# A change to a kernel

A Trainium2 kernel in raw Bass. Each change is traced through the code before it is run; then its result is given, and at the end why.

## The inputs

From the reference program:

~~~python
kernel_name = 'mk_macaron_d1_jaxref_r4_8f3172'
~~~

The reference program's inputs, by name, type and shape:

~~~text
L0_attn_x: float32 [2, 1024, 512]
L0_attn_w_qkv: float32 [1536, 512]
L0_attn_w_out: float32 [512, 512]
L0_attn_b_out: float32 [512]
L0_ffn_gate_up_proj: float32 [8, 704, 512]
L0_ffn_down_proj: float32 [8, 512, 352]
L0_ffn_router_w: float32 [8, 512]
~~~

## The kernel

This version passes the check below. Parts that the changes do not touch are left out, as marked.

~~~python
from contextlib import ExitStack, contextmanager
import concourse.bass as bass
from concourse import mybir
ALU = mybir.AluOpType
ACT = mybir.ActivationFunctionType
AX = mybir.AxisListType
F32 = mybir.dt.float32
F32R = mybir.dt.float32r
P = 128
BANK = 512
class Count:
    def __init__(self, seq, per_seq, credit=0):
        self.base, self.per_seq, self.n = seq * per_seq + credit, per_seq, 0
    def next(self, k=1):
        self.n += k
        return self.base + self.n
    def now(self):
        return self.base + self.n
    def ago(self, k):
        return self.base + (self.n - k)
@contextmanager
def looped(i, times, per_turn):
    before = [(c, c.base, c.n) for c in per_turn]
# ... lines 24 to 29 left out
def macaron_block(nc, x, w_gu, w_dn, w_router, w_qk, w_v, w_out, b_out, expert_rows, key_blocks, out):
    D = x.shape[1]
    KC = D // P
    SEQS = 2
    TOK = x.shape[0] // SEQS
    TT = TOK // P
    HALVES = TOK // BANK
    TPH = TT // HALVES
    NE = w_router.shape[2]
    PAIRS = w_dn.shape[0]
    TILES = 2 * PAIRS
    HEADS, DH = 16, 32
    HG = P // DH
    GROUPS = HEADS // HG
    STACK = 3 * DH
    SCALE = float(DH) ** -0.5
    EPS = 1e-5
# ... lines 47 to 53 stand in the diff
    GU = 2 * TILES * HALVES
    DN = 2 * PAIRS * TT + TT
    ST = GROUPS * HALVES * TT * 2
    STEPS = GROUPS * HALVES * TT
    STEP_LINKS = 3 * (7 + TT) + 2 * 9 + GROUPS * 2 * HALVES + HEADS * 2 + GROUPS * HALVES * 2 + 2
    assert AUX % 2 == 0 and DN % 2 == 0
    with ExitStack() as ctx:
        def sb(where, name, shape, dt=F32):
            return where.enter_context(nc.sbuf_tensor(name, shape, dt))
        def sem(name):
            return ctx.enter_context(nc.semaphore(name))
        x_sb = sb(ctx, "x_sb", [P, TT, D])
        hT_hi = sb(ctx, "hT_hi", [P, KC, TOK], F32R)
        hT_lo = sb(ctx, "hT_lo", [P, KC, TOK], F32R)
        ident = sb(ctx, "ident", [P, P])
        router_raw = sb(ctx, "router_raw", [P, KC, NE])
        router = sb(ctx, "router", [P, KC, 2 * NE], F32R)
        stats = sb(ctx, "stats", [P, TT, 6])
        moments = sb(ctx, "moments", [P, 5, TT])
        ln = sb(ctx, "ln", [P, 6, TT])
        block_rows = sb(ctx, "block_rows", [P, TT, P], F32R)
        head_rows = sb(ctx, "head_rows", [P, P], F32R)
        in_head = sb(ctx, "in_head", [P, HG, 1])
# ... lines 77 to 82 stand in the diff
            dn_lo = sb(moe, "dn_lo", [P, 4, D], F32R)
            silu = sb(moe, "silu", [P, 2, BANK])
            scaled = sb(moe, "scaled", [P, 2, BANK])
            acts = sb(moe, "acts", [P, 2, BANK])
            gu_raw = sb(moe, "gu_raw", [P, 2, 2 * KC * P])
            gu_hi = sb(moe, "gu_hi", [P, 2, 2 * KC * P], F32R)
            gu_lo = sb(moe, "gu_lo", [P, 2, 2 * KC * P], F32R)
            h_sb = sb(moe, "h_sb", [P, 2, D])
# ... lines 91 to 93 left out
            sel_all = sb(moe, "sel_all", [2 * NE, TILES, P])
            sel = sb(moe, "sel", [2 * NE, 2, P], F32R)
            logits_lo = sb(moe, "logits_lo", [P, TT, NE])
            logits = sb(moe, "logits", [P, TT, NE])
            top = sb(moe, "top", [P, TT, 1])
            shifted = sb(moe, "shifted", [P, TT, NE])
            expd = sb(moe, "expd", [P, TT, NE])
            beats = sb(moe, "beats", [P, NE, TT, NE])
            rank = sb(moe, "rank", [P, TT, NE])
            picked = sb(moe, "picked", [P, TT, NE])
            total = sb(moe, "total", [P, TT, 1])
# ... lines 105 to 111 stand in the diff
                qst.append(sb(att, f"qst{slot}", [P, HG, TOK], F32R))
                kst.append(sb(att, f"kst{slot}", [P, HG, TOK], F32R))
            probsT = sb(att, "probsT", [P, 2, HG, BANK])
            block_out = sb(att, "block_out", [P, TT, BANK])
            v_sb = sb(att, "v_sb", [P, TT, D])
# ... lines 117 to 135 left out
            w_hi = sb(att, "w_hi", [P, BANK], F32R)
            w_lo = sb(att, "w_lo", [P, BANK], F32R)
            term = sb(att, "term", [P, 2, BANK])
            acc = sb(att, "acc", [P, BANK])
# ... lines 140 to 146 stand in the diff
        head_in = [sem(f"head_in{h}") for h in range(HG)]
# ... lines 148 to 153 stand in the diff
        attn_w_hi, qk_w_hi = sem("attn_w_hi"), sem("qk_w_hi")
        probs_ready = sem("probs_ready")
        v_drained = sem("v_drained")
        ones_in_stack, beta_ready = sem("ones_in_stack"), sem("beta_ready")
        beta_zero = sem("beta_zero")
        out_copied = sem("out_copied")
        dve_step = sem("dve_step")
        var_ready, ln_ready, shifted_ready = sem("var_ready"), sem("ln_ready"), sem("shifted_ready")
        combine_ready, router_ready = sem("combine_ready"), sem("router_ready")
        aux_drained = sem("aux_drained")
        acts_done = sem("acts_done")
        act_hi_done, act_ready = sem("act_hi_done"), sem("act_ready")
        gu_lo_done, dn_lo_done = sem("gu_lo_done"), sem("dn_lo_done")
        attn_w_lo, qk_w_lo = sem("attn_w_lo"), sem("qk_w_lo")
        dn_drained = sem("dn_drained")
        below_ready, max_ready = sem("below_ready"), sem("max_ready")
        inv_ready = sem("inv_ready")
        sums_drained = sem("sums_drained")
        w_ready, outT_ready = sem("w_ready"), sem("outT_ready")
        aux_full, gate_full, up_full, dn_full = sem("aux_full"), sem("gate_full"), sem("up_full"), sem("dn_full")
        scores_full, out_full, v_full = sem("scores_full"), sem("out_full"), sem("v_full")
        probs_used = sem("probs_used")
        x_rows = x.rearrange("(s t p) d -> s p t d", s=SEQS, p=P)
# ... lines 177 to 183 stand in the diff
        FIRST_STEP = 3
        def queue_bank(k):
            if MOE_AUX + TT <= k < MOE_AUX + TT + ATT_AUX:
                return gu_ps[:, 2 + k % 4, :] if k % 4 < 2 else aux_ps[:, k % 4 - 2, :]
# ... lines 188 to 197 left out
        def attention_steps():
            steps = [[[], [], []] for _ in range(STEPS + 1)]
            for g in range(GROUPS):
                at = g * HALVES * TT
# ... lines 202 to 235 left out
        STACKED = GROUPS - 1
        HEAD_DMAS = 16 * 3 * 2
        def first_slot(part, lo, n):
            return (part * 2 + lo) * HALVES + n
# ... lines 240 to 255 stand in the diff
                            for s in range(2):
                                sp.wait_ge(gu_hi_done, hi_c.next())
                                sp.wait_ge(gu_lo_done, lo_c.next())
                                sp.dma_start(gu_raw[:, s, :], w_gu[i * 2 + s]).then_inc(gu_in[s], 16)
# ... lines 260 to 268 stand in the diff
                sp.dma_start(gu_raw[:].rearrange("p a d -> p (a d)"), w_v).then_inc(attn_w_in, 16)
                before_units = drained_c.next(MOE_AUX + TT)
                for g in range(GROUPS):
                    if g == 0:
                        sp.wait_ge(aux_drained, before_units)
                        sp.dma_start(first_out[:, 0, :], b_out.partition_broadcast(P)).then_inc(bias_in, 16)
                    else:
                        sp.wait_ge(aux_drained, before_units + (NUMBER[("proj", g - 1) + PROJ[-1]] + 1))
                    sp.dma_start(qk_raw[:].rearrange("p a c f -> p (a c f)"), w_qk[g]).then_inc(qk_w_in, 16)
                    if g == 1:
                        for h in range(HG):
                            for part in range(2):
                                for r in range(3):
                                    at = first_slot(part, r == 2 - part, 0)
# ... lines 283 to 285 left out
                    for k, (part, n) in enumerate(PROJ if g else []):
                        sp.wait_ge(aux_drained, before_units + (NUMBER[("proj", g, part, n)] + 1))
                        for r in range(3):
                            src = qkT_lo if r == 2 - part else qkT_hi
                            for h in range(HG):
                                sp.dma_start((kst if part else qst)[g % 2][r * DH:(r + 1) * DH, h, n * BANK:(n + 1) * BANK].bitcast(F32),
                                             src[h * DH:(h + 1) * DH, k % 2, :].bitcast(F32)).then_inc(stack_in[k], 16)
                sp.dma_start(wo_raw[:].rearrange("p c d -> p (c d)"), w_out).then_inc(attn_w_in, 16)
# ... lines 294 to 304 stand in the diff
            nc.gpsimd.memset(one_col[:], 0.0).then_inc(ident_zero, 1)
            pool.wait_ge(ident_zero, 2)
# ... lines 307 to 312 stand in the diff
                pool.wait_ge(bias_in, seq * 16 + 16)
                pool.wait_ge(aux_drained, drained_c.now())
                for t in range(TT):
                    nc.gpsimd.tensor_tensor(x_sb[:, t, :], x_sb[:, t, :], first_out[:, 0, :], ALU.add).then_inc(bias_added, 1)
                first = drained_c.now()
                for half in range(GROUPS * HALVES):
                    last = half == GROUPS * HALVES - 1
                    for j in range(1, TT):
                        pool.wait_ge(aux_drained, first + (NUMBER[("block", half, j)] + 1))
                        if half or j > 1:
                            pool.wait_ge(terms_added, seq * (GROUPS * HALVES * (TT - 1)) + (half * (TT - 1) + j - 1))
                        nc.gpsimd.tensor_tensor(acc[:], acc[:], term[:, j % 2, :], ALU.add).then_inc(terms_added, 1)
                    if not last:
                        pool.wait_ge(terms_added, seq * (GROUPS * HALVES * (TT - 1)) + (half + 1) * (TT - 1))
                        pool.wait_ge(inv_ready, seq * (GROUPS * HALVES - 1) + (half + 1))
                        if half == 0:
# ... lines 329 to 334 stand in the diff
            act.sem_inc(silu_ready, 2)
            act.sem_inc(gu_hi_done, 2)
            act.sem_inc(dn_hi_done, 1)
            act.sem_inc(probs_ready, 1)
            act.sem_inc(v_drained, 2)
            act.sem_inc(out_copied, 1)
            with act.Fori(0, SEQS) as seq:
                var_c, ln_c = Count(seq, 3), Count(seq, 3)
                full_c = Count(seq, AUX)
                drained_c = Count(seq, AUX, 2)
                shifted_c = Count(seq, 2)
                gin_c = [Count(seq, 2 * PAIRS), Count(seq, 2 * PAIRS)]
# ... lines 347 to 375 stand in the diff
                            act.wait_ge(acts_done, freed_c.next())
                            nc.scalar.activation(silu[:, n, :], gu_ps[:, n, :], ACT.Silu).then_inc(silu_ready, 1)
# ... lines 378 to 389 stand in the diff
                    pair(1, True, first=True)
                    per = {gin_c[0]: 2, gin_c[1]: 2, din_c: 2, gate_c: 4 * HALVES, up_c: 4 * HALVES,
                           freed_c: 4 * HALVES, dn_c: 2 * TT}
                    with act.Fori(0, LOOP_PAIRS) as i:
                        with looped(i, LOOP_PAIRS, per):
                            for k in range(2):
                                dn_c.next(TT)
                                pair(i * 2 + 2 + k, True, s0=2 * k)
                    dn_c.next(TT)
                    pair(PAIRS - 1, False)
                    act.wait_ge(up_full, up_c.now())
                    if split_v:
# ... lines 402 to 410 stand in the diff
                        nc.scalar.activation(kst[slot][STACK:STACK + 2 * TT, h, :].rearrange("r (j k) -> r j k", k=P),
                                             key_rows[STACK:STACK + 2 * TT, :].unsqueeze(2).to_broadcast([2 * TT, TT, P]),
                                             ACT.Copy).then_inc(ones_in_stack, 1)
                def split_qk(g):
                    act.wait_ge(qk_w_in, qin_c.next() * 16)
                    nc.scalar.activation(qk_hi[:], qk_raw[:], ACT.Copy).then_inc(qk_w_hi, 1)
                split_qk(0)
                act.wait_ge(aux_drained, drained_c.now())
# ... lines 419 to 441 left out
                for step, places in enumerate(attention_steps()):
# ... lines 443 to 459 left out
                    if step == WO_STEP:
                        act.wait_ge(attn_w_in, seq * 32 + 32)
                        for quarter in stack_in:
                            act.wait_ge(quarter, (seq + 1) * (STACKED * UNIT_DMAS))
# ... lines 464 to 470 stand in the diff
            v = nc.vector
            dve.sem_inc(aux_drained, 2)
            dve.sem_inc(acts_done, 2)
            dve.sem_inc(gu_lo_done, 2)
            dve.sem_inc(dn_lo_done, 1)
            dve.sem_inc(dn_drained, 2)
            dve.sem_inc(sums_drained, 1)
            dve.wait_ge(consts_done, 2)
            for j in range(TT):
                ins = v.tensor_copy(block_rows[:, j, :].rearrange("p (h d) -> p h d", d=DH),
# ... lines 481 to 491 left out
            with dve.Fori(0, SEQS) as seq:
                step_c = Count(seq, STEP_LINKS)
                full_c, drained_c = Count(seq, AUX), Count(seq, AUX, 2)
                std_c, exp_c = Count(seq, 3), Count(seq, 2)
                silu_c, up_c = Count(seq, GU, 2), Count(seq, GU)
                acts_c, act_hi_c = Count(seq, GU, 2), Count(seq, GU)
                ghi_c, dhi_c = Count(seq, 2 * TILES, 2), Count(seq, 2 * PAIRS, 1)
                dn_c = Count(seq, DN)
                qhi_c = Count(seq, GROUPS)
                def link(ins):
                    ins.then_inc(dve_step, 1)
                    dve.wait_ge(dve_step, step_c.next())
                def aux_unit():
                    bank = queue_bank(full_c.n)
# ... lines 506 to 515 stand in the diff
                    v.tensor_scalar(moments[:, 3, :], moments[:, 2, :], 1.0 / D, EPS, ALU.mult, ALU.add)
# ... lines 517 to 522 stand in the diff
                    link(v.scalar_tensor_tensor(out=ln[:, 3, :], in0=ln[:, 3, :], scalar=-0.5, in1=ln[:, 0, :],
                                                op0=ALU.mult, op1=ALU.mult))
                    link(v.scalar_tensor_tensor(out=ln[:, 4, :], in0=ln[:, 3, :], scalar=1.5, in1=ln[:, 2, :],
                                                op0=ALU.add, op1=ALU.mult))
                    v.scalar_tensor_tensor(out=ln[:, 5, :], in0=moments[:, 0, :], scalar=-0.5, in1=ln[:, 4, :],
                                           op0=ALU.mult, op1=ALU.mult).then_inc(ln_ready, 1)
                    for t in range(TT):
                        cols = slice(t * P, (t + 1) * P)
                        ps = aux_unit().rearrange("p (c q) -> p c q", c=KC)
# ... lines 532 to 537 stand in the diff
                    v.tensor_tensor(logits[:], ps[:, :, 0:NE], logits_lo[:], ALU.add).then_inc(aux_drained, 1)
                    dve.wait_ge(aux_drained, drained_c.now())
                    link(v.tensor_reduce(top[:], logits[:], AX.X, ALU.max))
                    v.tensor_tensor(shifted[:], logits[:], top[:].to_broadcast([P, TT, NE]),
                                    ALU.subtract).then_inc(shifted_ready, 1)
                    for e in range(NE):
                        for cols, op in ((slice(0, e + 1), ALU.is_gt), (slice(e + 1, NE), ALU.is_ge)):
                            k = cols.stop - cols.start
                            if k:
                                ins = v.tensor_tensor(beats[:, e, :, cols], logits[:, :, e:e + 1].to_broadcast([P, TT, k]),
# ... lines 548 to 562 left out
                def split_gu(s):
                    dve.wait_ge(gu_hi_done, ghi_c.next())
                    v.tensor_tensor(gu_lo[:, s, :], gu_raw[:, s, :], gu_hi[:, s, :].bitcast(F32),
                                    ALU.subtract).then_inc(gu_lo_done, 1)
                def evacuate(s0, split_next):
# ... lines 568 to 570 left out
                    for s in range(2):
                        for n in range(HALVES):
                            cols = slice(n * BANK, (n + 1) * BANK)
# ... lines 574 to 576 left out
                            dve.wait_ge(up_full, up_c.next())
                            dve.wait_ge(aux_drained, drained_c.now())
                            v.tensor_tensor(acts[:, n, :], scaled[:, n, :], gu_ps[:, 2 + n, :],
                                            ALU.mult).then_inc(acts_done, 1)
                            dve.wait_ge(acts_done, acts_c.next())
                            v.tensor_copy(act_hi[:, s0 + s, cols], acts[:, n, :]).then_inc(act_hi_done, 1)
                            dve.wait_ge(act_hi_done, act_hi_c.next())
                            v.tensor_tensor(act_lo[:, s0 + s, cols], acts[:, n, :],
# ... lines 585 to 604 stand in the diff
                        with looped(i, LOOP_PAIRS, per):
                            evacuate(0, True)
                            add_down()
                            evacuate(2, True)
# ... lines 609 to 620 stand in the diff
                    dve.wait_ge(qk_w_hi, qhi_c.next())
                    v.tensor_tensor(qk_lo[:], qk_raw[:], qk_hi[:].bitcast(F32), ALU.subtract).then_inc(qk_w_lo, 1)
                split_qk()
                def proj_unit(g, part, n):
                    k = PROJ.index((part, n))
                    if g:
                        hi, lo = qkT_hi[:, k % 2, :], qkT_lo[:, k % 2, :]
                    else:
                        hi, lo = block_out[:, first_slot(part, 0, n), :].bitcast(F32R), block_out[:, first_slot(part, 1, n), :]
# ... lines 630 to 656 left out
                def weights(half):
                    n = half % HALVES
                    dve.wait_ge(probs_used, seq * STEPS + (2 + (half + 1) * TT))
                    if half:
                        dve.wait_ge(terms_added, seq * (GROUPS * HALVES * (TT - 1)) + (half * (TT - 1) - 1))
                    v.tensor_tensor(term[:, 0, :], dn_ps[:, 1, :], betaT[:, n * BANK:(n + 1) * BANK],
                                    ALU.mult).then_inc(sums_drained, 1)
                    dve.wait_ge(sums_drained, seq * (GROUPS * HALVES) + (half + 2))
                    link(v.tensor_copy(w_hi[:], term[:, 0, :]))
                    v.tensor_tensor(w_lo[:], term[:, 0, :], w_hi[:].bitcast(F32), ALU.subtract).then_inc(w_ready, 1)
# ... lines 667 to 680 left out
                def split_out(src, half):
                    g, n = divmod(half, HALVES)
                    cols = slice(n * BANK, (n + 1) * BANK)
# ... lines 684 to 706 left out
                for step, places in enumerate(attention_steps()):
# ... lines 708 to 719 left out
                    for place in range(3):
                        for u in places[place]:
# ... lines 722 to 725 left out
                            elif u[0] == "beta":
                                v.tensor_copy(betaT[:, u[2] * BANK:(u[2] + 1) * BANK], aux_unit()).then_inc(aux_drained, 1)
                            else:
                                finish_unit(u)
                        if place == 1 and step and step % TT == 0:
                            weights(step // TT - 1)
# ... lines 732 to 737 stand in the diff
                    if t == 2:
                        finish(GROUPS * HALVES - 1)
# ... lines 740 to 746 stand in the diff
        @block.tensor
        def _(pe):
            def product(ps, lhs, rhs, last=None):
                parts = [(c, a, b) for a, b in ((0, 0), (0, 1), (1, 0)) for c in range(KC)]
                for n, (c, a, b) in enumerate(parts):
                    mm = pe.matmul(ps, lhs(c, a), rhs(c, b), start=n == 0, stop=n == len(parts) - 1)
                return mm
            pe.sem_inc(probs_used, 2)
            pe.wait_ge(consts_done, 2)
            pe.wait_ge(router_ready, 5)
            with pe.Fori(0, SEQS) as seq:
                h_c = Count(seq, 3 * TT)
                aux_c = Count(seq, AUX)
                gate_c, up_c = Count(seq, GU), Count(seq, GU)
                ghi_c, glo_c = Count(seq, 2 * TILES, 2), Count(seq, 2 * TILES, 2)
                dhi_c, dlo_c = Count(seq, 2 * PAIRS, 1), Count(seq, 2 * PAIRS, 1)
                act_c = Count(seq, GU)
                dn_c = Count(seq, DN)
# ... lines 765 to 768 left out
                def aux_bank():
                    k = aux_c.n
                    aux_c.next()
                    pe.wait_ge(aux_drained, aux_c.ago(2) if MOE_AUX + TT <= k < MOE_AUX + TT + ATT_AUX else aux_c.now())
                    return queue_bank(k)
                def drained(unit):
# ... lines 775 to 805 stand in the diff
                    pe.wait_ge(dn_lo_done, dlo_c.next())
                    for t in range(TT):
                        cols = slice(t * P, (t + 1) * P)
                        at = dn_c.n % 2
                        pe.wait_ge(dn_drained, dn_c.next())
                        parts = [(s, a, b) for a, b in ((0, 0), (0, 1), (1, 0)) for s in (s0, s0 + 1)]
                        for n, (s, a, b) in enumerate(parts):
# ... lines 813 to 843 stand in the diff
                    pe.wait_ge(combine_ready, cw_c.next())
                    for n in range(HALVES):
                        ps = aux_bank()
                        for q in range(TPH):
                            mm = pe.transpose(ps[0:2 * NE, q * P:(q + 1) * P],
                                              combine_s[:, n * TPH + q, :].bitcast(F32), ident[:])
# ... lines 850 to 856 stand in the diff
                def w512(c, lo):
                    w = (gu_lo if lo else gu_hi)[:].rearrange("p a (b d) -> p (a b) d", d=D)
                    return w[:, c, :]
                pe.wait_ge(silu_ready, gate_c.now() + 2)
                def v_tile(t):
                    pe.wait_ge(v_drained, seq * TT + (t + 1))
                    product(gu_ps[:, t % 2, :], lambda c, lo: hT(lo, c, slice(t * P, (t + 1) * P)), w512).then_inc(v_full, 1)
# ... lines 864 to 870 left out
                def a_unit(g, u):
                    if u[0] == "scores":
# ... lines 873 to 879 left out
                        mm = pe.matmul(ps, qst[g % 2][0:STACK, h, qt * P:(qt + 1) * P],
                                       kst[g % 2][0:STACK, h, kh * BANK:(kh + 1) * BANK], start=True, stop=True)
                    else:
# ... lines 883 to 886 left out
                        for c in range(TPH):
                            mm = pe.transpose(ps[0:2 * TT, c * P:(c + 1) * P],
                                              neg_max_s[:, n * TPH + c, :, :].rearrange("p j b -> p (j b)").bitcast(F32), ident[:])
                    mm.then_inc(aux_full, 1)
                def beta_unit(g, n):
# ... lines 892 to 894 left out
                    for c in range(TPH):
                        mm = pe.transpose(ps[:, c * P:(c + 1) * P],
# ... lines 897 to 907 left out
                def probs_v(step):
# ... lines 909 to 913 left out
                    for h in range(HG):
                        mm = pe.matmul(dn_ps[h * DH:(h + 1) * DH, 0, :], v_sb[:, kt, g * P + h * DH:g * P + (h + 1) * DH],
                                       probsT[:, step % 2, h, :], start=True, stop=True, tile_position=(0, h * DH))
                    mm.then_inc(out_full, 1)
                def roinv_sums(step):
# ... lines 919 to 921 left out
                    for h in range(HG):
                        mm = pe.matmul(dn_ps[h * DH:(h + 1) * DH, 1, :], one_col[:, DH - 1 - kt:2 * DH - 1 - kt],
# ... lines 924 to 978 left out
def kernel(L0_attn_x, L0_attn_w_qkv, L0_attn_w_out, L0_attn_b_out, L0_ffn_gate_up_proj, L0_ffn_down_proj,
# ... lines 980 to 986 left out
    D = shape[-1]
    KC = D // P
    E, H2, _ = L0_ffn_gate_up_proj.shape
    H = H2 // 2
    TILES = E * H // P
# ... lines 992 to 995 left out
    router = own(np.asarray(L0_ffn_router_w).T.reshape(KC, P, E).transpose(1, 0, 2))
# ... lines 997 to 1002 left out
    expert_rows = np.tile(np.equal(np.arange(E)[:, None], rows[None, :]), (2, 1)).astype(np.float32)
# ... lines 1004 to 1014 left out
~~~

## The check

Each version is built for the chip and then run in the instruction-level simulator with its race detector on. The run must end, and the outputs must be finite and agree with the reference within bounds. A version can fail by a data race, a semaphore race, a deadlock, NaN or inf, wrong values, a read of memory that it has not written, or a refusal by the build. The simulator fills memory that was never written with NaN and refuses most reads of bytes that still belong to an earlier tile.

## Change 1, to the kernel above

~~~diff
--- before.py
+++ after.py
@@ -47,7 +47,7 @@
     LOOP_PAIRS = (PAIRS - 3) // 2
     assert TILES * P == expert_rows.shape[1] and PAIRS == 3 + 2 * LOOP_PAIRS and HALVES == 2
     A_UNITS = HG * (TT * HALVES + HALVES)
-    MOE_AUX = TT + 1 + HALVES + TILES * HALVES
+    MOE_AUX = TT + HALVES + 1 + HALVES + TILES * HALVES
     FINISH = GROUPS * HALVES * (1 + TT)
     ATT_AUX = GROUPS * (2 * HALVES + A_UNITS + HALVES) + FINISH
     AUX = 2 * MOE_AUX + TT + ATT_AUX
@@ -77,6 +77,7 @@
         one_col = sb(ctx, "one_col", [P, 2 * DH - 1])
         key_rows = sb(ctx, "key_rows", [P, TT])
         inv_sum = sb(ctx, "inv_sum", [P, BANK])
+        table_out = sb(ctx, "table_out", [P, 1])
         with ExitStack() as moe:
             dn_raw = sb(moe, "dn_raw", [P, 2, D])
             dn_hi = sb(moe, "dn_hi", [P, 4, D], F32R)
@@ -105,7 +106,10 @@
             inv_total = sb(moe, "inv_total", [P, TT, 1])
             combine = sb(moe, "combine", [P, TT, NE])
             combine_s = sb(moe, "combine_s", [P, TT, 2 * NE], F32R)
+            with ExitStack() as under_combineT:
+                logitsT_sb = sb(under_combineT, "logitsT_sb", [2 * NE, TOK])
             combineT = sb(moe, "combineT", [2 * NE, TOK], F32R)
+            x_first = sb(moe, "x_first", [P, TT, D])
         with ExitStack() as att:
             qst, kst = [], []
             for slot in range(2):
@@ -140,7 +144,9 @@
         gu_ps = ctx.enter_context(nc.psum_tensor("gu_ps", [P, 4, BANK], F32))
         aux_ps = ctx.enter_context(nc.psum_tensor("aux_ps", [P, 2, BANK], F32))
         dn_ps = ctx.enter_context(nc.psum_tensor("dn_ps", [P, 2, BANK], F32))
-        x_in, x_out, const_in, bias_in = sem("x_in"), sem("x_out"), sem("const_in"), sem("bias_in")
+        x_in = [sem(f"x_in{n}") for n in range(HALVES)]
+        x_out = [sem(f"x_out{n}") for n in range(HALVES)]
+        const_in, bias_in = sem("const_in"), sem("bias_in")
         gu_in = [sem("gu_in0"), sem("gu_in1")]
         dn_in, sel_in, attn_w_in, qk_w_in = sem("dn_in"), sem("sel_in"), sem("attn_w_in"), sem("qk_w_in")
         stack_in = [sem(f"stack_in{k}") for k in range(2 * HALVES)]
@@ -148,6 +154,7 @@
         ident_zero, consts_done = sem("ident_zero"), sem("consts_done")
         bias_added, terms_added = sem("bias_added"), sem("terms_added")
         mean_ready = sem("mean_ready")
+        x_free = sem("x_free")
         std_ready, h_ready, exp_ready = sem("std_ready"), sem("h_ready"), sem("exp_ready")
         silu_ready = sem("silu_ready")
         gu_hi_done, dn_hi_done = sem("gu_hi_done"), sem("dn_hi_done")
@@ -177,7 +184,7 @@
         out_rows = out.rearrange("(s t p) d -> s p t d", s=SEQS, p=P)
         WO_STEP = (GROUPS - 1) * HALVES * TT + 1
         SPLIT_STEP = 5
-        INVERT_STEP = [TT - 2, 2]
+        INVERT_STEP = [TT - 1, 2]
         V_AHEAD = 2
         PROJ = [(0, 0), (1, 0), (0, 1), (1, 1)]
         PROJ_STEP = {(0, 0): TT - 1, (1, 0): TT + TPH - 1, (0, 1): 2 * TT - 1, (1, 1): 2 * TT - 1}
@@ -240,16 +247,15 @@
         block = ctx.enter_context(nc.Block())
         @block.sync
         def _(sp):
-            sp.sem_inc(x_out, 16)
             sp.dma_start(router_raw[:], w_router).then_inc(const_in, 16)
             sp.dma_start(key_rows[STACK:STACK + 2 * TT, :], key_blocks).then_inc(const_in, 16)
+            def load_sel():
+                sp.dma_start(sel_all[:].rearrange("e j r -> e (j r)"), expert_rows).then_inc(sel_in, 16)
+            load_sel()
             with sp.Fori(0, SEQS) as seq:
                 hi_c, lo_c = Count(seq, 2 * TILES), Count(seq, 2 * TILES)
                 dhi_c, dlo_c = Count(seq, 2 * PAIRS), Count(seq, 2 * PAIRS)
                 drained_c = Count(seq, AUX, 2)
-                dn_c = Count(seq, DN, 2)
-                def load_sel():
-                    sp.dma_start(sel_all[:].rearrange("e j r -> e (j r)"), expert_rows).then_inc(sel_in, 16)
                 def load_moe():
                     with sp.Fori(0, PAIRS) as i:
                         with looped(i, PAIRS, {hi_c: 2, lo_c: 2, dhi_c: 1, dlo_c: 1}):
@@ -260,9 +266,9 @@
                             sp.wait_ge(dn_hi_done, dhi_c.next())
                             sp.wait_ge(dn_lo_done, dlo_c.next())
                             sp.dma_start(dn_raw[:].rearrange("p a d -> p (a d)"), w_dn[i]).then_inc(dn_in, 16)
-                sp.wait_ge(x_out, seq * 16 + 16)
-                sp.dma_start(x_sb[:], x_rows[seq]).then_inc(x_in, 16)
-                load_sel()
+                for n in range(HALVES):
+                    tiles = slice(n * TPH, (n + 1) * TPH)
+                    sp.dma_start(x_first[:, tiles, :], x_rows[seq][:, tiles, :]).then_inc(x_in[n], 16)
                 load_moe()
                 sp.wait_ge(gu_hi_done, hi_c.now() + 2)
                 sp.wait_ge(gu_lo_done, lo_c.now() + 2)
@@ -294,11 +300,8 @@
                 sp.wait_ge(probs_used, seq * STEPS + (2 + STEPS))
                 load_sel()
                 load_moe()
-                dn_c.next(PAIRS * TT + TT)
-                dn_c.next(PAIRS * TT)
-                sp.wait_ge(dn_drained, dn_c.now())
-                sp.dma_start(out_rows[seq], x_sb[:]).then_inc(x_out, 16)
-            sp.wait_ge(x_out, 16 * (SEQS + 1))
+            for stored in x_out:
+                sp.wait_ge(stored, 16 * SEQS)
         @block.gpsimd
         def _(pool):
             nc.gpsimd.memset(ident[:], 0.0).then_inc(ident_zero, 1)
@@ -307,6 +310,7 @@
             nc.gpsimd.memset(one_col[:, DH - 1:DH], 1.0).then_inc(consts_done, 1)
             nc.gpsimd.affine_select(out=ident[:], in_=ident[:], compare_op=ALU.not_equal, fill=1.0, base=0,
                                     pattern=[[-1, P]], channel_multiplier=1).then_inc(consts_done, 1)
+            pool.sem_inc(x_free, 1)
             with pool.Fori(0, SEQS) as seq:
                 drained_c = Count(seq, AUX, 2)
                 drained_c.next(MOE_AUX + TT)
@@ -329,6 +333,13 @@
                             pool.wait_ge(bias_added, (seq + 1) * TT)
                         nc.gpsimd.tensor_tensor(first_out[:, half, :] if half < HALVES else acc[:], acc[:], inv_sum[:],
                                                 ALU.mult).then_inc(mean_ready, 1)
+                for n in range(HALVES):
+                    pool.wait_ge(dn_drained, seq * DN + (2 + DN - (HALVES - 1 - n) * TPH))
+                    tiles = slice(n * TPH, (n + 1) * TPH)
+                    pool.dma_start(out_rows[seq][:, tiles, :], x_sb[:, tiles, :]).then_inc(x_out[n], 16)
+                for n in range(HALVES):
+                    pool.wait_ge(x_out[n], (seq + 1) * 16)
+                pool.sem_inc(x_free, 1)
         @block.scalar
         def _(act):
             act.wait_ge(consts_done, 2)
@@ -347,29 +358,35 @@
                 din_c = Count(seq, 2 * PAIRS)
                 gate_c, up_c, freed_c = Count(seq, GU), Count(seq, GU), Count(seq, GU)
                 dn_c = Count(seq, DN)
-                qin_c, sel_c = Count(seq, GROUPS), Count(seq, 2)
+                qin_c = Count(seq, GROUPS)
                 scores_c, used_c, out_c = Count(seq, ST), Count(seq, STEPS), Count(seq, STEPS)
                 below_c = Count(seq, HEADS)
-                def layer_norm():
+                def load_table(function):
+                    nc.scalar.activation(table_out[:], ident[:, 0:1], function)
+                def layer_norm(src):
+                    load_table(ACT.Sqrt)
                     act.wait_ge(var_ready, var_c.next())
                     nc.scalar.activation(ln[:, 1, :], ln[:, 0, :], ACT.Sqrt).then_inc(std_ready, 1)
                     act.wait_ge(ln_ready, ln_c.next())
                     for t in range(TT):
                         if t >= 2:
                             act.wait_ge(aux_full, full_c.next())
-                        nc.scalar.activation(h_sb[:, t % 2, :], x_sb[:, t, :], ACT.Identity,
+                        nc.scalar.activation(h_sb[:, t % 2, :], src[:, t, :], ACT.Identity,
                                              scale=ln[:, 4, t:t + 1], bias=ln[:, 5, t:t + 1]).then_inc(h_ready, 1)
                     full_c.next(2)
                 def split_gu(s, j):
                     act.wait_ge(gu_in[s], gin_c[s].next() * 16)
                     nc.scalar.activation(sel[:, s, :], sel_all[:, bass.ds(j, 1), :], ACT.Copy)
                     nc.scalar.activation(gu_hi[:, s, :], gu_raw[:, s, :], ACT.Copy).then_inc(gu_hi_done, 1)
+                def split_dn(s0):
+                    act.wait_ge(dn_in, din_c.next() * 16)
+                    nc.scalar.activation(dn_hi[:, s0:s0 + 2, :], dn_raw[:], ACT.Copy).then_inc(dn_hi_done, 1)
                 def pair(p, split_next, first=False, s0=None):
                     s0 = s0 if s0 is not None else 2 * (p % 2)
                     if not first:
                         act.wait_ge(dn_full, dn_c.now())
-                    act.wait_ge(dn_in, din_c.next() * 16)
-                    nc.scalar.activation(dn_hi[:, s0:s0 + 2, :], dn_raw[:], ACT.Copy).then_inc(dn_hi_done, 1)
+                    if not (first and s0 == 0):
+                        split_dn(s0)
                     for s in range(2):
                         for n in range(HALVES):
                             act.wait_ge(gate_full, gate_c.next())
@@ -378,12 +395,16 @@
                         up_c.next(HALVES)
                         if split_next:
                             act.wait_ge(up_full, up_c.now())
+                            if first and s0 == 0:
+                                act.wait_ge(acts_done, up_c.now() + 2)
                             split_gu(s, p * 2 + 2 + s)
-                def moe(split_v):
-                    act.wait_ge(sel_in, sel_c.next() * 16)
+                def moe(src, split_v):
+                    act.wait_ge(sel_in, seq * 16 + (16 if split_v else 32))
                     split_gu(0, 0)
                     split_gu(1, 1)
-                    layer_norm()
+                    layer_norm(src)
+                    split_dn(0)
+                    load_table(ACT.Exp)
                     act.wait_ge(shifted_ready, shifted_c.next())
                     nc.scalar.activation(expd[:], shifted[:], ACT.Exp).then_inc(exp_ready, 1)
                     pair(0, True, first=True)
@@ -402,9 +423,9 @@
                         act.wait_ge(attn_w_in, seq * 32 + 16)
                         nc.scalar.activation(gu_hi[:], gu_raw[:], ACT.Copy).then_inc(attn_w_hi, 1)
                     dn_c.next(2 * TT)
-                moe(True)
+                moe(x_first, True)
                 full_c.n = MOE_AUX
-                layer_norm()
+                layer_norm(x_sb)
                 drained_c.next(MOE_AUX + TT)
                 def ones_for_max(slot):
                     for h in range(HG):
@@ -464,7 +485,7 @@
                         nc.scalar.activation(wo_hi[:], wo_raw[:], ACT.Copy).then_inc(attn_w_hi, 1)
                 dn_c.next(TT)
                 full_c.n = AUX - MOE_AUX
-                moe(False)
+                moe(x_sb, False)
                 assert dn_c.n == DN and gate_c.n == GU and used_c.n == STEPS
         @block.vector
         def _(dve):
@@ -506,10 +527,7 @@
                     dve.wait_ge(aux_full, full_c.next())
                     drained_c.next()
                     return bank
-                def layer_norm():
-                    for t in range(TT):
-                        stat = v.bn_stats(stats[:, t, :], x_sb[:, t, :])
-                    link(stat)
+                def layer_norm(before_std=None, router=False):
                     v.tensor_tensor(moments[:, 0, :], stats[:, :, 1], stats[:, :, 4], ALU.add)
                     v.tensor_tensor(moments[:, 1, :], stats[:, :, 1], stats[:, :, 4], ALU.subtract)
                     link(v.tensor_tensor(moments[:, 2, :], stats[:, :, 2], stats[:, :, 5], ALU.add))
@@ -517,6 +535,8 @@
                     link(v.scalar_tensor_tensor(out=moments[:, 4, :], in0=moments[:, 1, :], scalar=0.25,
                                                 in1=moments[:, 1, :], op0=ALU.mult, op1=ALU.mult))
                     v.tensor_tensor(ln[:, 0, :], moments[:, 3, :], moments[:, 4, :], ALU.add).then_inc(var_ready, 1)
+                    if before_std:
+                        before_std()
                     dve.wait_ge(std_ready, std_c.next())
                     link(v.reciprocal(ln[:, 2, :], ln[:, 1, :]))
                     link(v.tensor_tensor(ln[:, 3, :], ln[:, 2, :], ln[:, 2, :], ALU.mult))
@@ -532,6 +552,9 @@
                         link(v.tensor_copy(hT_hi[:, :, cols], ps))
                         v.tensor_tensor(hT_lo[:, :, cols], ps, hT_hi[:, :, cols].bitcast(F32),
                                         ALU.subtract).then_inc(aux_drained, 1)
+                        if router and (t + 1) % TPH == 0:
+                            half = slice((t // TPH) * BANK, (t // TPH + 1) * BANK)
+                            v.tensor_copy(logitsT_sb[:, half], aux_unit()[0:2 * NE, :]).then_inc(aux_drained, 1)
                 def route():
                     ps = aux_unit()[:, 0:TT * 2 * NE].rearrange("p (t e) -> p t e", t=TT)
                     link(v.tensor_copy(logits_lo[:], ps[:, :, NE:2 * NE]))
@@ -585,20 +608,33 @@
                                             act_hi[:, s0 + s, cols].bitcast(F32), ALU.subtract).then_inc(act_ready, 1)
                         if split_next:
                             split_gu(s)
-                def add_down():
+                def tile_stats(t):
+                    dve.wait_ge(dn_drained, dn_c.now() + (1 if t < TT - 1 else 2))
+                    ins = v.bn_stats(stats[:, t, :], x_sb[:, t, :])
+                    if t == TT - 1:
+                        link(ins)
+                def add_down(src=x_sb, last=False):
                     for t in range(TT):
                         at = dn_c.n % 2
                         dve.wait_ge(dn_full, dn_c.next())
-                        v.scalar_tensor_tensor(out=x_sb[:, t, :], in0=dn_ps[:, at, :], scalar=0.5, in1=x_sb[:, t, :],
+                        v.scalar_tensor_tensor(out=x_sb[:, t, :], in0=dn_ps[:, at, :], scalar=0.5, in1=src[:, t, :],
                                                op0=ALU.mult, op1=ALU.add).then_inc(dn_drained, 1)
-                def moe(split_v):
-                    layer_norm()
-                    split_gu(0)
-                    split_gu(1)
+                        if last and t:
+                            tile_stats(t - 1)
+                    if last:
+                        tile_stats(TT - 1)
+                def moe(first):
+                    if first:
+                        layer_norm(before_std=lambda: split_gu(0), router=True)
+                        split_gu(1)
+                    else:
+                        layer_norm(router=True)
                     route()
                     evacuate(0, True)
                     evacuate(2, True)
-                    add_down()
+                    if first:
+                        dve.wait_ge(x_free, seq + 1)
+                    add_down(x_first if first else x_sb)
                     per = {full_c: 4 * HALVES, drained_c: 4 * HALVES, silu_c: 4 * HALVES, up_c: 4 * HALVES,
                            acts_c: 4 * HALVES, act_hi_c: 4 * HALVES, ghi_c: 4, dhi_c: 2, dn_c: 2 * TT}
                     with dve.Fori(0, LOOP_PAIRS) as i:
@@ -609,12 +645,15 @@
                             add_down()
                     evacuate(0, False)
                     add_down()
-                    if split_v:
+                    if first:
                         dve.wait_ge(attn_w_hi, seq * 2 + 1)
                         v.tensor_tensor(gu_lo[:], gu_raw[:], gu_hi[:].bitcast(F32), ALU.subtract).then_inc(attn_w_lo, 1)
-                    add_down()
-                    dve.wait_ge(dn_drained, dn_c.now() + 2)
-                dve.wait_ge(x_in, seq * 16 + 16)
+                    add_down(last=first)
+                for t in range(TT):
+                    if t % TPH == 0:
+                        dve.wait_ge(x_in[t // TPH], seq * 16 + 16)
+                    stat = v.bn_stats(stats[:, t, :], x_first[:, t, :])
+                link(stat)
                 moe(True)
                 layer_norm()
                 def split_qk():
@@ -732,6 +771,8 @@
                 finish(GROUPS * HALVES - 2)
                 for u in last_units():
                     finish_unit(u)
+                split_gu(0)
+                split_gu(1)
                 dve.wait_ge(aux_drained, before_units + (NUMBER[("sum", GROUPS * HALVES - 1)] + 1))
                 dve.wait_ge(bias_added, (seq + 1) * TT)
                 for t in range(TT):
@@ -740,7 +781,9 @@
                     at = dn_c.n % 2
                     dve.wait_ge(dn_full, dn_c.next())
                     v.tensor_tensor(x_sb[:, t, :], dn_ps[:, at, :], x_sb[:, t, :], ALU.add).then_inc(dn_drained, 1)
-                dve.wait_ge(dn_drained, dn_c.now() + 2)
+                    if t:
+                        tile_stats(t - 1)
+                tile_stats(TT - 1)
                 moe(False)
                 assert step_c.n == STEP_LINKS, step_c.n
                 assert full_c.n == AUX and dn_c.n == DN and up_c.n == GU
@@ -775,31 +818,37 @@
                     pe.wait_ge(aux_drained, aux_c.base + (unit + 1 + 2))
                 def hT(lo, c, cols):
                     return (hT_lo if lo else hT_hi)[:, c, cols]
-                def layer_norm():
-                    for t in range(TT):
+                def transposes(tiles):
+                    for t in tiles:
                         pe.wait_ge(h_ready, h_c.next())
                         ps = aux_bank()
                         for c in range(KC):
                             mm = pe.transpose(ps[:, c * P:(c + 1) * P], h_sb[:, t % 2, c * P:(c + 1) * P], ident[:])
                         mm.then_inc(aux_full, 1)
-                def unit(s, n, before_combine=None):
-                    sl, cols = s % 2, slice(n * BANK, (n + 1) * BANK)
-                    def w(part):
-                        return lambda c, lo: (gu_lo if lo else gu_hi)[:, sl, (part * KC + c) * P:(part * KC + c + 1) * P]
+                def weights(s, part):
+                    return lambda c, lo: (gu_lo if lo else gu_hi)[:, s % 2, (part * KC + c) * P:(part * KC + c + 1) * P]
+                def weights_split():
+                    pe.wait_ge(gu_hi_done, ghi_c.next())
+                    pe.wait_ge(gu_lo_done, glo_c.next())
+                def gate(s, n):
                     pe.wait_ge(silu_ready, gate_c.next())
-                    product(gu_ps[:, n, :], w(0), lambda c, lo: hT(lo, c, cols)).then_inc(gate_full, 1)
-                    if before_combine:
-                        before_combine()
+                    product(gu_ps[:, n, :], weights(s, 0),
+                            lambda c, lo: hT(lo, c, slice(n * BANK, (n + 1) * BANK))).then_inc(gate_full, 1)
+                def combine_weights(s, n):
                     ps = aux_bank()
-                    pe.matmul(ps, sel[:, sl, :], combineT[:, cols], start=True, stop=True).then_inc(aux_full, 1)
+                    pe.matmul(ps, sel[:, s % 2, :], combineT[:, n * BANK:(n + 1) * BANK],
+                              start=True, stop=True).then_inc(aux_full, 1)
+                def up(s, n):
                     pe.wait_ge(acts_done, up_c.next())
-                    product(gu_ps[:, 2 + n, :], w(1), lambda c, lo: hT(lo, c, cols)).then_inc(up_full, 1)
-                def gate_up(s0, before_combine=None):
+                    product(gu_ps[:, 2 + n, :], weights(s, 1),
+                            lambda c, lo: hT(lo, c, slice(n * BANK, (n + 1) * BANK))).then_inc(up_full, 1)
+                def gate_up():
                     for s in range(2):
-                        pe.wait_ge(gu_hi_done, ghi_c.next())
-                        pe.wait_ge(gu_lo_done, glo_c.next())
+                        weights_split()
                         for n in range(HALVES):
-                            unit(s, n, before_combine if (s, n) == (0, 0) else None)
+                            gate(s, n)
+                            combine_weights(s, n)
+                            up(s, n)
                 def down(s0):
                     pe.wait_ge(act_ready, act_c.next(2 * HALVES))
                     pe.wait_ge(dn_hi_done, dhi_c.next())
@@ -813,31 +862,56 @@
                             mm = pe.matmul(dn_ps[:, at, :], (act_lo if a else act_hi)[:, s, cols],
                                            (dn_lo if b else dn_hi)[:, s, :], start=n == 0, stop=n == len(parts) - 1)
                         mm.then_inc(dn_full, 1)
-                def moe():
-                    first = aux_c.n
-                    layer_norm()
+                def logitsT(n):
+                    cols = slice(n * BANK, (n + 1) * BANK)
+                    ps = aux_bank()
+                    for c in range(KC):
+                        pe.matmul(ps[0:2 * NE, :], router[:, c, :], hT_hi[:, c, cols], start=c == 0, stop=False)
+                    for c in range(KC):
+                        mm = pe.matmul(ps[0:NE, :], router[:, c, 0:NE], hT_lo[:, c, cols], start=False, stop=c == KC - 1)
+                    mm.then_inc(aux_full, 1)
+                def logits():
+                    drained(aux_c.n - 1)
                     ps = aux_bank()
                     for t in range(TT):
-                        drained(first + t)
-                        cols = slice(t * P, (t + 1) * P)
-                        lg = ps[:, t * 2 * NE:(t + 1) * 2 * NE]
-                        for c in range(KC):
-                            pe.matmul(lg, hT_hi[:, c, cols], router[:, c, :], start=c == 0, stop=False)
-                        for c in range(KC):
-                            mm = pe.matmul(lg[:, 0:NE], hT_lo[:, c, cols], router[:, c, 0:NE], start=False, stop=c == KC - 1)
+                        mm = pe.matmul(ps[:, t * 2 * NE:(t + 1) * 2 * NE], logitsT_sb[:, t * P:(t + 1) * P],
+                                       ident[0:2 * NE, 0:2 * NE], start=True, stop=True)
                     mm.then_inc(aux_full, 1)
-                    gate_up(0, before_combine=combine_rows)
-                    gate_up(2)
+                def first_pair():
+                    transposes(range(TPH))
+                    weights_split()
+                    drained(aux_c.n - 1)
+                    gate(0, 0)
+                    logitsT(0)
+                    transposes(range(TPH, TT))
+                    drained(aux_c.n - 1)
+                    logitsT(1)
+                    up(0, 0)
+                    logits()
+                    gate(0, 1)
+                    up(0, 1)
+                    weights_split()
+                    for n in range(HALVES):
+                        gate(1, n)
+                    combine_rows()
+                    for n in range(HALVES):
+                        combine_weights(0, n)
+                    for n in range(HALVES):
+                        combine_weights(1, n)
+                        up(1, n)
+                def moe():
+                    first_pair()
+                    gate_up()
                     down(0)
                     per = {aux_c: 4 * HALVES, gate_c: 4 * HALVES, up_c: 4 * HALVES, ghi_c: 4, glo_c: 4,
                            dhi_c: 2, dlo_c: 2, act_c: 4 * HALVES, dn_c: 2 * TT}
                     with pe.Fori(0, LOOP_PAIRS) as i:
                         with looped(i, LOOP_PAIRS, per):
-                            gate_up(0)
+                            gate_up()
                             down(2)
-                            gate_up(2)
+                            gate_up()
                             down(0)
-                    gate_up(0)
+                    gate_up()
                     down(2)
                     down(0)
                 def combine_rows():
@@ -850,7 +924,7 @@
                         mm.then_inc(aux_full, 1)
                     drained(aux_c.n - 1)
                 moe()
-                layer_norm()
+                transposes(range(TT))
                 drained(aux_c.n - 1)
                 pe.wait_ge(attn_w_hi, seq * 2 + 1)
                 pe.wait_ge(attn_w_lo, seq * 2 + 1)
~~~

### Trace

1. Hunks in order.
- MOE_AUX grows by HALVES.
- New SBUF: table_out; logitsT_sb, released before combineT takes its place; x_first in the moe stack.
- x_in and x_out become lists; x_free is new; INVERT_STEP[0] moves from TT-2 to TT-1.
- SP: sel_all loads once before the loop and once per sequence; x goes to x_first in halves; the store leaves SP.
- Pool: stores x_sb by halves, then raises x_free.
- ScalarE: table preloads; layer_norm takes a source; split_dn moves earlier; an added acts_done wait; new sel_in values.
- VectorE: stats move out of layer_norm; logitsT_sb copies; tile_stats inside add_down; split_gu moves; add_down reads x_first.
- TensorE: layer_norm becomes transposes, unit is split up, and first_pair puts logitsT units between the transposes.

2. Sizes: HALVES is asserted 2 and BANK is 512. `x_sb [P, TT, D]` with P-row tiles gives TOK = 1024, TT = 8, TPH = 4. The aux units of one moe, in TensorE's order under first_pair, are:
- indices 0..3: T0..T3
- index 4: logitsT(0)
- indices 5..8: T4..T7
- index 9: logitsT(1)
- index 10: logits
- indices 11, 12: combine_rows
- then TILES*HALVES combine units

The sum is 8+2+1+2+TILES*2, which equals the new MOE_AUX.

3. VectorE takes aux units in the same order. Its layer_norm(router=True) copies a logitsT unit after t = 3 and after t = 7, each with its own aux_unit(); route takes index 10. Unit counts and bank alternation agree on these two engines.

4. ScalarE also counts aux_full. Are its counts adapted to logitsT(0) in the middle? The lines are `if t >= 2: act.wait_ge(aux_full, full_c.next())` and then the activation into `h_sb[:, t % 2, :]`. Only the source operand changed. In sequence 0 the waits are t=2:1, t=3:2, t=4:3, t=5:4, t=6:5, t=7:6.

5. What each wait must prove: h_sb[t % 2] is free once the transposes of tile t-2 have read it. Tile i's transposes raise aux_full to i+1 for i ≤ 3, but to i+2 for i ≥ 4.
- t=4 waits 3, so T2 is done: right.
- t=5 waits 4, so T3 is done: right.
- t=6 waits 5, which logitsT(0) supplies at index 4. T4, which reads slot 0, only raises the count to 6.
- t=7 waits 6, which is T4; it needs T5, which gives 7.

6. Could another line hold t=6 back until T4 has read slot 0? ScalarE's only waits in the loop are the aux_full ones. T4 on TensorE waits for h_ready 5 (the write of t=4) and for aux_bank: aux_drained ≥ 6 with a credit of 2, so T0..T3 drained. Neither keeps ScalarE waiting. Once logitsT(0) completes, ScalarE may overwrite h_sb[:, 0, :] with tile 6 while TensorE starts T4's four transposes from the same bytes. If T4 is delayed, it even reads tile 6 in place of tile 4. The Trainium skill states that engines run in parallel and are ordered only through semaphores, and no semaphore lies between these accesses. A write-after-read race remains, and again for slot 1 at t=7.

7. Does it depend on unlucky timing? gate(0,0) stands before logitsT(0), so ScalarE has time to finish t=5 and sit at the count-5 wait. The signal that releases it is the one immediately before T4 in TensorE's stream. The unordered pair exists on every schedule, in both moe calls of each sequence. The attention layer norm uses transposes(range(TT)) with full_c.n = MOE_AUX, no unit between, and stays right.

8. Remaining places, x_sb and the store. Pool waits for seq*DN + 2 + DN - 4 and then the full DN+2; with the credit of 2 these mean tiles 0..3 and then 4..7 drained. x_free starts at 1 and gains 1 per sequence after both x_out waits; VectorE waits seq + 1 before its first x_sb write. Closed by `dve.wait_ge(x_free, seq + 1)`.

9. tile_stats: after add t ≥ 1, dn_c.now()+1 with the credit of 2 means tile t-1 is drained; the last one uses now()+2. One link per layer norm remains, three in all, so STEP_LINKS holds.

10. sel_in: 16 before the loop and 16 per sequence. Waits are 16 and 32 in sequence 0, 32 and 48 in sequence 1. They match. sel[0] is overwritten only after `act.wait_ge(acts_done, up_c.now() + 2)`, so the deferred combine_weights(0, n) have been consumed.

11. logitsT_sb and combineT share bytes. logits() reads logitsT_sb before route; combineT is written later, after combine_rows' aux_full, and the next logitsT copy follows VectorE's consumption of all combine units. x_first's reload for the next sequence follows the SP waits of load_moe, which lie well after attention. Persistent initialisations in the attention stack are in lines left out.

12. Deadlock? first_pair's gate(0,0) and gate(0,1) use the silu credits, and up(0,0) and up(0,1) the acts_done credits. gate(1,0) needs silu (0,0), which needs exp, which needs logits, issued earlier. VectorE's early split_gu(0) needs only ScalarE's split, issued before layer_norm. No cycle is seen. The logits matmul takes fp32 for both operands and writes PSUM, which is legal.

13. Forecast: build and counts appear sound, and the h_sb reuse is unordered on every schedule. The race detector should report ScalarE's write of tile 6 against T4's read first; wrong values would be only the consequence.

Verdict before the run: it fails with a data race (chance of passing: 5 in 100).

### Result

The version failed with a data race.

~~~text
RaceCondition: Single-core race (core 0)
WRITE(h_sb) without proper synchronization with prior op READ(h_sb) which is PE instruction #37, but this WRITE is only synchronized with PE instructions through #36.
Prior Instruction I-6904 :  PE Matmult wait:S[aux_drained]>=R[PE_tmp_6869] out=[dt.float32@aux_ps_set+512:[[1024, 128], [1, 128]]] in=[dt.float32@ident_set:[[128, 128], [1, 128]], dt.float32@h_sb_set:[[1024, 128], [1, 128]]] start_tensor_calc=True stop_tensor_calc=True is_transpose=True tile_size=(128, 128) tile_position=(0, 0) 
Current Instruction I-950 : ACT Activation wait:S[aux_full]>=R[Activation_tmp_947] out=[dt.float32@h_sb_set:[[1024, 128], [1, 512]]] in=[dt.float32@x_first_set+3072:[[4096, 128], [1, 512]], dt.float32@ln_set+46:[[48, 128], [1, 1]], dt.float32@ln_set+38:[[48, 128], [1, 1]], 0] func=ActivationFunctionType.Identity  update:S[h_ready]++1
~~~

## Trying a fix

Steps 5 and 6 found it: the write from x_first_set+3072 is tile 6, released after PE #36, the last logitsT(0) matmul; #37 is T4's first transpose. ScalarE must skip that unit, in router norms only, so both slots wait for T4 and T5.

~~~diff
--- before.py
+++ after.py
@@ -364,5 +364,5 @@
                 def load_table(function):
                     nc.scalar.activation(table_out[:], ident[:, 0:1], function)
-                def layer_norm(src):
+                def layer_norm(src, router=False):
                     load_table(ACT.Sqrt)
                     act.wait_ge(var_ready, var_c.next())
@@ -370,4 +370,6 @@
                     act.wait_ge(ln_ready, ln_c.next())
                     for t in range(TT):
+                        if router and t == TPH + 2:
+                            full_c.next()
                         if t >= 2:
                             act.wait_ge(aux_full, full_c.next())
@@ -403,5 +405,5 @@
                     split_gu(0, 0)
                     split_gu(1, 1)
-                    layer_norm(src)
+                    layer_norm(src, router=True)
                     split_dn(0)
                     load_table(ACT.Exp)
~~~

In router norms the waits become 1, 2, 3, 4, 6, 7, so tiles 6 and 7 follow T4 and T5. TensorE issues both without needing tile 6, so no cycle arises. full_c ends one higher, but the assignments to full_c.n reset it before each later norm. The attention norm is unchanged. The remaining risk is a second fault, likely in left-out lines or in the overlap of x_first with the attention stack. Chance of passing: 88 in 100.

The patched version passed the check.

The run confirms that the skipped `logitsT(0)` count removes the reported race and that no second fault appears in the check; the patched version was not run on a chip. It cures the fault and adds no more order than slot reuse needs. It gives up only the unsafe overlap of writing tiles 6 and 7 before T4 and T5 have read, and keeps the whole change.

## Why change 1 failed

The rule comes from the code: a wait on a counting semaphore proves a given transpose is done only if the count cannot be reached before the increment on that transpose or on a later matmul or transpose of TensorE. Before the change, unit i of a norm was tile i, so the count t-1 proved that tile t-2 had been read.

A chip would be exposed too: the Trainium skill's architecture overview says unsynchronised concurrent access by engines is a real hazard. T4 may transpose tile 6 in place of tile 4 (not run).

The trace in hindsight. Steps 4 to 6 decided it, and their counts hold when recomputed. The result confirms the write of tile 6 against T4's read; the t=7 pair in step 6 is ordered by the same repair line but was not named by the message. Step 7's remark that "ScalarE has time" is a guess about timing that the finding does not need. Step 11 leans on left-out lines for the combineT write and the attention buffers; the patched version leaves those lines alone and passed.

To carry over. When a new unit that raises a shared counting semaphore is inserted between existing producers, recount each consumer's waits on it, including waits that only guard reuse of a buffer on another engine.
